# A change to a kernel

A Trainium2 kernel in raw Bass. Each change is traced through the code before it is run; then its result is given, and at the end why.

## The inputs

From the reference program:

~~~python
kernel_name = 'mk_conv_preact_d4_conv_nchw64_r2_b1ac08'
~~~

The reference program's inputs, by name, type and shape:

~~~text
x: float32 [32, 32, 56, 56]
L0_conv_W: float32 [56, 56]
L1_conv_spatial_weight: float32 [25]
L2_conv_w: float32 [1, 1, 3]
L3_conv_temperature: float32 [4, 1, 1]
L3_conv_w_qkv: float32 [160, 32]
L3_conv_w_dw3: float32 [160, 1, 3, 3]
L3_conv_w_dw5: float32 [160, 1, 5, 5]
L3_conv_w_dw7: float32 [160, 1, 7, 7]
L3_conv_w_fuse: float32 [160, 480]
L3_conv_b_fuse: float32 [160]
L3_conv_w_proj: float32 [32, 32]
~~~

## The kernel

This version passes the check below. Parts that the changes do not touch are left out, as marked.

~~~python
from contextlib import ExitStack
from itertools import chain
import numpy as np
import concourse.bass as bass
from concourse import mybir
B, C, H, W = 32, 32, 56, 56
N = H * W
P = 128
TB = P // C
T = B // TB
CS = C // 2
UB = P // CS
U = B // UB
R1 = 2
HP = H + 2 * R1
R3 = 3
WP = W + 2 * R3
XPN = WP * WP + 4
O = 5 * C
NG = 2 * 7
NF = 4
SEG = N // NF
TC = 112
NM = SEG // TC
EPS_GN = 1e-5
NWD = 5
NP = 4
ARENA = 48400
# ... lines 29 to 54 left out
def size(piece):
    return piece[1] * piece[4] * piece[6]
def pair_views(buf, piece, unit):
    base, nb, sb, j0, ng, sg, w, d = piece
    u = unit
    if sg == 0:
        if sb == 0:
            lo = (base + j0) * u
            return buf[:, lo:lo + w * u], buf[:, lo + d * u:lo + (d + w) * u]
        r = buf[:, base * u:(base + nb * sb) * u].rearrange("p (b r) -> p b r", r=sb * u)
        return r[:, :, j0 * u:(j0 + w) * u], r[:, :, (j0 + d) * u:(j0 + d + w) * u]
    if sb == 0:
        r = buf[:, (base + j0) * u:(base + j0 + ng * sg) * u].rearrange(
            "p (g two k) -> p g two k", two=2, k=w * u)
        return r[:, :, 0, :], r[:, :, 1, :]
    r = buf[:, base * u:(base + nb * sb) * u].rearrange("p (b r) -> p b r", r=sb * u)
    r = r[:, :, j0 * u:(j0 + ng * sg) * u].rearrange("p b (g two k) -> p b g two k", two=2, k=w * u)
    return r[:, :, :, 0, :], r[:, :, :, 1, :]
def packed_view(buf, at, piece, unit):
    _, nb, sb, _, ng, sg, w, _ = piece
    r = buf[:, at * unit:(at + size(piece)) * unit]
    if sg == 0:
        return r if sb == 0 else r.rearrange("p (b k) -> p b k", b=nb)
    if sb == 0:
        return r.rearrange("p (g k) -> p g k", g=ng)
    return r.rearrange("p (b g k) -> p b g k", b=nb, g=ng)
def placed(stages):
    out, at = [], 0
    for pieces in stages:
        rows, here = [], 0
        for piece in pieces:
            rows.append((piece, here))
            here += size(piece)
        out.append((at, rows, here))
        at += here
    return out, at
# ... lines 91 to 94 left out
        for piece, at in rows:
# ... lines 96 to 117 left out
def touched(lot):
    base = set()
    for (at, nb, sb, j0, ng, sg, w, d), _ in lot:
        for b in range(nb):
            for g in range(ng):
                for i in range(w):
                    low = at + b * sb + j0 + g * sg + i
                    base |= {low, low + d}
    return base
BIG = 2048
ROW_NET, ROW_PAIRS = placed(network(N))
ROW_LOTS = in_lots([rows for _, rows, _ in ROW_NET])
LAST_LEVEL = next(q for q, (_, rows, _) in enumerate(ROW_NET) if rows[0][0][7] == BIG)
LOT_AT = [(0, max(sum(size(x) for x, _ in first) for first, _ in part))
          for part in (ROW_LOTS[:LAST_LEVEL], ROW_LOTS[LAST_LEVEL:])]
LOT_TMP = max(at + max(sum(size(x) for x, _ in second) for _, second in part)
              for (_, at), part in zip(LOT_AT, (ROW_LOTS[:LAST_LEVEL], ROW_LOTS[LAST_LEVEL:])))
for q, (first, second) in enumerate(ROW_LOTS):
    assert sum(size(x) for x, _ in first + second) == ROW_NET[q][2]
# ... lines 137 to 139 left out
IMG_NET, IMG_PAIRS = placed(network(H))
TMP = max(max(n for _, _, n in ROW_NET), W * max(n for _, _, n in IMG_NET))
HALF_TAPS = [(0, 1), (0, 2)] + [(dh, dw) for dh in (1, 2) for dw in range(-2, 3)]
def tap(dh, dw):
    return (dh + R1) * (2 * R1 + 1) + dw + R1
def program(nc, x, wdct_t, keep, ident_in, same_batch, same_head, shifts, sw, gate_w, temp,
            wqkv, dw3, dw5, dw7, fuse_t, bias_in, proj_t, out):
    f32, u8 = mybir.dt.float32, mybir.dt.uint8
    ALU, ACT, AX = mybir.AluOpType, mybir.ActivationFunctionType, mybir.AxisListType
    ctx = ExitStack()
    with ctx:
        img = nc.dram_tensor("img", (2, B, N), f32).ap()
        ydct = nc.dram_tensor("ydct", (B, 2, N), f32).ap()
        x3d = nc.dram_tensor("x3d", (B * C, N), f32).ap()
        xpad = nc.dram_tensor("xpad", (B * C, XPN), f32).ap()
        prodd = nc.dram_tensor("prodd", (B * C, N), f32).ap()
        rd = nc.dram_tensor("rd", (B * C, N), f32).ap()
        row_masks = nc.dram_tensor("row_masks", (T, P, ROW_PAIRS), u8).ap()
        img_masks = nc.dram_tensor("img_masks", (U * 2, P, IMG_PAIRS * W), u8).ap()
# ... lines 159 to 164 left out
        def sb(name, shape, dt=f32):
            return ctx.enter_context(nc.sbuf_tensor(name, shape, dt))
        arena = sb("arena", [P, ARENA])
        masks = sb("masks", [P, 4, TMP], u8)
# ... lines 169 to 177 left out
        psum = ctx.enter_context(nc.psum_tensor("psum", [P, 8, 512], f32))
        def take(state, cols):
            at = state[0]
            state[0] += cols
            assert state[0] <= ARENA, state
            return arena[:, at:at + cols]
        sems = {}
        def sem(name):
            if name not in sems:
                sems[name] = ctx.enter_context(nc.semaphore(name))
            return sems[name]
        round_done = sem("round_done")
        go = {n: sem("go_" + n) for n in ("pe", "act", "dve", "pool")}
        def end_round(eng, name):
            eng.drain().then_inc(round_done, 1)
            eng.wait_ge(go[name], 1)
            eng.sem_clear(go[name])
        def close_round(sp, used):
            sp.wait_ge(round_done, len(go))
            for s in used:
                sp.sem_clear(s)
            sp.sem_clear(round_done)
            for n in go:
                sp.sem_inc(go[n], 1)
        def newton(link, root, square, spare):
            link(nc.vector.tensor_tensor(spare, root, root, ALU.mult))
            link(nc.vector.scalar_tensor_tensor(out=spare, in0=spare, scalar=-0.5, in1=square,
                                                op0=ALU.mult, op1=ALU.mult))
            link(nc.vector.scalar_tensor_tensor(out=root, in0=spare, scalar=1.5, in1=root,
                                                op0=ALU.add, op1=ALU.mult))
# ... lines 208 to 215 left out
        st = [0]
# ... lines 217 to 225 left out
        NI = 2 * B
# ... lines 227 to 269 left out
            def link(ins):
                done[0] += 1
                ins.then_inc(s_chain, 1)
                dve.wait_ge(s_chain, done[0])
# ... lines 274 to 322 left out
        def setup_scalar(act):
            act.wait_ge(s_sq_in, 1)
            nc.scalar.activation(small[0:NI, 3:4], small[0:NI, 2:3], ACT.Sqrt).then_inc(s_sq_out, 1)
            for i in range(8):
                act.wait_ge(s_dct1, i + 1)
                nc.scalar.activation(imgt[0:H, 8 * i:8 * i + 8, :],
                                     psum[0:H, i % 4, 0:448].rearrange("p (i j) -> p i j", j=W), ACT.Copy).then_inc(s_dct1c, 1)
            for g in range(NG):
                act.wait_ge(s_wmm, g + 1)
                nc.scalar.activation(wt[:, g, :], psum[:, g % 4, 0:O], ACT.Copy).then_inc(s_wcp, 1)
        def setup_tensor(pe):
            pe.wait_ge(s_const, 16 * CONSTS)
# ... lines 335 to 363 left out
        CONSTS = 9 + 2 * 6 + 8 + TB * (1 + NWD)
# ... lines 365 to 373 left out
        st = [a_free]
# ... lines 375 to 377 left out
        rn = take(st, HP * HP).rearrange("p (h w) -> p h w", w=HP)
        EH = H // 2 + R1
        NH = len(HALF_TAPS)
        NT = 2 * NH
# ... lines 382 to 389 left out
        NB = N // TC
# ... lines 391 to 399 left out
        GATE_AT, NORM_AT = 4, 16
        END_SLOTS = 8
        def rect(v, r0, rows, dh, dw):
            return v[:, r0 + dh:r0 + dh + rows, R1 + dw:R1 + dw + W]
        def img3(v):
            return v.rearrange("p (h w) -> p h w", w=W)
# ... lines 406 to 421 left out
            def __init__(self, dve):
                self.dve, self.done, self.norms = dve, 0, 0
            def link(self, ins):
                self.done += 1
                ins.then_inc(a_ch, 1)
                self.dve.wait_ge(a_ch, self.done)
            def moments(self, x):
                for i in range(7):
                    last = nc.vector.bn_stats(stats[:, i, :], x[:, i * 448:(i + 1) * 448])
                self.link(last)
                self.link(nc.vector.bn_aggr(small[:, 0:2], stats[:, :, :].rearrange("p a b -> p (a b)")))
                nc.vector.tensor_scalar_add(small[:, 2:3], small[:, 1:2], EPS_GN).then_inc(a_sqi, 1)
            def normalise(self, dst, x):
                self.norms += 1
                self.dve.wait_ge(a_sqo, self.norms)
                self.link(nc.vector.reciprocal(small[:, 4:5], small[:, 3:4]))
                newton(self.link, small[:, 4:5], small[:, 2:3], small[:, 5:6])
                return nc.vector.tensor_scalar(dst, img3(x), small[:, 0:1], small[:, 4:5], ALU.subtract, ALU.mult)
# ... lines 440 to 504 left out
            def read_half(h):
                dve.wait_ge(a_acc, NH * (h + 1))
                for i in range(4):
                    at = (N // 2) * h + 392 * i
                    last = nc.vector.tensor_tensor(xt[k][:, at:at + 392], xt[k][:, at:at + 392],
                                                   psum[:, i, 0:392], ALU.add)
                last.then_inc(a_half, 1)
# ... lines 512 to 544 left out
        def a_spread_scalar(act):
            for v, out_ in ((nr, wide[0]), (nt, wide[1])):
                nc.scalar.activation(out_, v.unsqueeze(2).to_broadcast([TC, NB * TB, C]), ACT.Copy).then_inc(a_wide, 1)
            for i in range(7):
                act.wait_ge(a_rt, i + 1)
                nc.scalar.activation(rni[:, 8 * i:8 * i + 8, :],
                                     psum[:, i, 0:448].rearrange("p (h w) -> p h w", w=W), ACT.Copy).then_inc(a_rni, 1)
        def a_root_scalar(act, n):
            act.wait_ge(a_sqi, n)
            nc.scalar.activation(small[:, 3:4], small[:, 2:3], ACT.Sqrt).then_inc(a_sqo, 1)
        def a_end_scalar(act):
            a_root_scalar(act, 1)
            act.wait_ge(a_yc, 1)
            nc.scalar.activation(small[:, 13:14], gatep, ACT.Exp, scale=-1.0).then_inc(a_e, 1)
            a_root_scalar(act, 2)
        def a_start_scalar(act, k, norms, taps):
            a_root_scalar(act, norms + 1)
            act.wait_ge(a_norm, 1)
            if taps:
                act.wait_ge(a_acc, NH + 1)
            nc.scalar.activation(img3(g0), xi[k], ACT.Square).then_inc(a_sq, 1)
            act.wait_ge(a_n2, 4)
            nc.scalar.activation(n2, n2p, ACT.Copy).then_inc(a_n2e, 1)
            act.wait_ge(a_n2e, 1)
            nc.scalar.activation(nr, n2, ACT.Sqrt).then_inc(a_nrm, 1)
        def a_gate_tensor(pe):
            pe.wait_ge(a_yv, 1)
            nc.tensor.matmul(gatep, convm[:, :], small[:, 12:13], start=True, stop=True).then_inc(a_yc, 1)
            pe.wait_ge(a_e, 1)
        def a_norm_tensor(pe, part):
            pe.wait_ge(a_sq, 1)
            for k in range(NB * part // 4, NB * (part + 1) // 4):
                last = nc.tensor.matmul(n2p[:, TB * k:TB * k + TB], g0[:, TC * k:TC * k + TC], ones4[:, 0::C],
                                        start=True, stop=True)
            last.then_inc(a_n2, 1)
            if part == 3:
                pe.wait_ge(a_n2e, 1)
# ... lines 582 to 593 left out
            def dots(g):
                pe.wait_ge(a_pr, g + 1)
                if g:
                    pe.wait_ge(a_s, g)
                for i in range(4):
                    n = W * min(8, EH - 8 * i)
                    last = nc.tensor.matmul(psum[:, 4 + i, 0:n], ones4, prd[g % 2][:, 448 * i:448 * i + n],
                                            start=True, stop=True)
                last.then_inc(a_dot, 1)
# ... lines 603 to 628 left out
        def a_init(dve):
            for v in (*xn, *ss):
                nc.vector.memset(v, 0.0)
            nc.vector.memset(rn, 1.0)
            nc.vector.memset(xp, 0.0)
            nc.vector.memset(yt, 1e-8).then_inc(a_init_done, 1)
            dve.wait_ge(a_init_done, 1)
        def a_round_scalar(act, k, ends, starts):
            a_spread_scalar(act)
            if ends:
                a_end_scalar(act)
            if starts:
                a_start_scalar(act, 1 - k, 2 if ends else 0, True)
            end_round(act, "act")
        def a_round_vector(dve, k, ends, starts):
            steps = Chain(dve)
            def beside():
                if ends:
                    yield from a_end_vector(steps, 1 - k)
                else:
                    for _ in range(END_SLOTS):
                        yield
                if starts:
                    yield from a_start_vector(steps, 1 - k)
            a_vector(steps, k, beside())
            end_round(dve, "dve")
        def a_round_tensor(pe, ends, starts):
            a_tensor(pe, ends, starts)
            end_round(pe, "pe")
        def a_round_pool(pool):
            end_round(pool, "pool")
# ... lines 660 to 662 left out
        st = [0]
# ... lines 664 to 667 left out
        SI = len(IMG_NET)
        def turned(v):
            return v.rearrange("p (h w) -> p w h", w=W)
        def b_load(sp, u, dst, loaded):
            for b in range(UB):
                sp.dma_start(dst[CS * b:CS * b + CS, :], xpad_u[u, b, 0:CS]).then_inc(loaded, 16)
        def b_begin(sp):
            b_load(sp, 0, bin_, b_in)
            b_load(sp, 0, bx, b_out)
        def b_sync(sp, u, beside, more=True):
            count = [0] * 4
            for d in range(2):
                for s, (at, _, n) in enumerate(IMG_NET):
                    q = d * SI + s
                    sp.wait_ge(b_mk, q + 1)
                    sp.dma_start(img_masks[2 * u + d, :, at * W:(at + n) * W], masks[:, q % 4, 0:n * W]).then_inc(b_mst[q % 4], 16)
                    count[q % 4] += 1
                    if q == 2:
# ... lines 686 to 698 left out
            for i in range(4):
                sp.wait_ge(b_mst[i], 16 * count[i])
            if not more:
                sp.wait_ge(b_out, 16 * UB)
# ... lines 703 to 717 left out
        def b_scalar(act, beside):
            act.wait_ge(b_in, 16 * UB)
            nc.scalar.activation(img3(bk[0]), bini, ACT.Copy).then_inc(b_cp, 1)
            for d in range(2):
                if d == 1:
                    act.wait_ge(b_hi, SI)
                    act.wait_ge(b_cp, SI + 1)
                    nc.scalar.activation(img3(bk[0]), turned(bk[SI % 2]), ACT.Copy).then_inc(b_cp, 1)
                for s, (_, rows, _) in enumerate(IMG_NET):
                    q = d * SI + s
# ... lines 728 to 742 left out
            act.wait_ge(b_out, 16 * UB)
            nc.scalar.activation(bxi, turned(bk[SI % 2]), ACT.Copy).then_inc(b_xp, 1)
            for _ in beside:
                pass
# ... lines 747 to 765 left out
        st = [0]
# ... lines 767 to 772 left out
        WS_AT = st[0]
        SLOTS = 4
        SR = len(ROW_NET)
        def word(b, w):
            return pay[b].rearrange("p (n w) -> p n w", w=NP)[:, :, w]
        c_in, c_mm, c_ev = [sem("c_in0"), sem("c_in1")], sem("c_mm"), sem("c_ev")
        c_sems = [*c_in, c_mm, c_ev]
        CROWS = 8
        CCH = H // CROWS
        CSPAN = (CROWS + 6) * WP
        C_BANKS = 4
        st = [WS_AT]
# ... lines 785 to 787 left out
            def load(i):
                at = CROWS * WP * chunks[i]
                for b in range(TB):
                    for j in range(4):
                        sp.dma_start(cx[i % 2][b][C * j:C * j + C].rearrange("p h w -> p (h w)"),
                                     xpad_tb[t, b, :, at + j:at + j + CSPAN]).then_inc(c_in[i % 2], 16)
# ... lines 794 to 816 left out
        def c_scalar(act, b, chunks, pace):
# ... lines 818 to 820 left out
            for r in chunks:
                for w in range(NWD):
# ... lines 823 to 827 left out
                    for _ in range(pace):
                        yield
        d_vcp, d_vlo, d_vhi, d_mk = sem("d_vcp"), sem("d_vlo"), sem("d_vhi"), sem("d_mk")
        d_cp, d_lo, d_hi = ([sem(f"d_{n}{k}") for k in range(2)] for n in ("cp", "lo", "hi"))
        d_mst = [sem(f"d_mst{i}") for i in range(4)]
        d_sems = [d_vcp, d_vlo, d_vhi, d_mk, *d_cp, *d_lo, *d_hi, *d_mst]
        def lot_rows(q, k):
            here = LOT_AT[q >= LAST_LEVEL][k]
            for piece, at in ROW_LOTS[q][k]:
                yield piece, at, here
                here += size(piece)
        def wide_mask(q, piece, at):
            n = size(piece)
            return masks[:, q % 4, at:at + n].unsqueeze(2).to_broadcast([P, n, NP])
        def d_sync(sp, t, beside):
            count = [0] * 4
            for q, (at, _, n) in enumerate(ROW_NET):
                sp.wait_ge(d_mk, q + 1)
                sp.dma_start(row_masks[t, :, at:at + n], masks[:, q % 4, 0:n]).then_inc(d_mst[q % 4], 16)
                count[q % 4] += 1
                if q:
                    for _ in range(SLOTS):
                        next(beside, None)
            for _ in beside:
                pass
            for i in range(4):
                sp.wait_ge(d_mst[i], 16 * count[i])
        def d_scalar(act, b, beside):
            def keep_v(q):
                if q:
                    act.wait_ge(d_vhi, q)
                for piece, at in ROW_NET[q][1]:
                    last = nc.scalar.activation(packed_view(vtmp, at, piece, 1), pair_views(vrow[b], piece, 1)[0],
                                                ACT.Copy)
                last.then_inc(d_vcp, 1)
            def keep_pay(q, k):
                if q:
                    act.wait_ge(d_hi[k], q)
                if q == LAST_LEVEL and k == 0:
                    act.wait_ge(d_hi[1], q)
                for piece, _, here in lot_rows(q, k):
                    last = nc.scalar.activation(packed_view(ptmp, here, piece, NP), pair_views(pay[b], piece, NP)[0],
                                                ACT.Copy)
                last.then_inc(d_cp[k], 1)
            keep_v(0)
            keep_pay(0, 0)
            keep_pay(0, 1)
            keep_v(1)
            for s in range(SR):
                if s + 1 < SR:
                    keep_pay(s + 1, 0)
                    keep_pay(s + 1, 1)
                if s + 2 < SR:
                    keep_v(s + 2)
                for _ in range(SLOTS):
                    next(beside, None)
            for _ in beside:
                pass
        def d_vector(dve, b, beside):
            def compare(q):
                dve.wait_ge(d_vcp, q + 1)
                if q >= 4:
                    dve.wait_ge(d_mst[q % 4], 16 * (q // 4))
                for piece, at in ROW_NET[q][1]:
                    last = nc.vector.tensor_tensor(packed_view(masks[:, q % 4, :], at, piece, 1),
                                                   packed_view(vtmp, at, piece, 1), pair_views(vrow[b], piece, 1)[1],
                                                   ALU.is_gt)
                last.then_inc(d_mk, 1)
            def lower_v(q):
                for piece, at in ROW_NET[q][1]:
                    lo, hi = pair_views(vrow[b], piece, 1)
                    last = nc.vector.tensor_tensor(lo, packed_view(vtmp, at, piece, 1), hi, ALU.min)
                last.then_inc(d_vlo, 1)
            def upper_v(q):
                dve.wait_ge(d_vlo, q + 1)
                for piece, at in ROW_NET[q][1]:
                    hi = pair_views(vrow[b], piece, 1)[1]
                    last = nc.vector.tensor_tensor(hi, packed_view(vtmp, at, piece, 1), hi, ALU.max)
                last.then_inc(d_vhi, 1)
            def lower(q, k):
                dve.wait_ge(d_cp[k], q + 1)
                if k == 0:
                    dve.wait_ge(d_mk, q + 1)
                for piece, at, _ in lot_rows(q, k):
                    lo, hi = pair_views(pay[b], piece, NP)
                    last = nc.vector.copy_predicated(lo, wide_mask(q, piece, at), hi)
                last.then_inc(d_lo[k], 1)
            def upper(q, k):
                dve.wait_ge(d_lo[k], q + 1)
                for piece, at, here in lot_rows(q, k):
                    hi = pair_views(pay[b], piece, NP)[1]
                    last = nc.vector.copy_predicated(hi, wide_mask(q, piece, at), packed_view(ptmp, here, piece, NP))
                last.then_inc(d_hi[k], 1)
            compare(0)
            lower_v(0)
            upper_v(0)
            for s in range(SR):
                ahead = s + 1 < SR
                lower(s, 0)
                next(beside, None)
                if ahead:
                    compare(s + 1)
                upper(s, 0)
                next(beside, None)
                lower(s, 1)
                next(beside, None)
                if ahead:
                    lower_v(s + 1)
                upper(s, 1)
                if ahead:
                    upper_v(s + 1)
                next(beside, None)
            for _ in beside:
                pass
        E_ROOT, E_RECIP, E_SCALE, E_TR, E_SEG, E_SEGS, E_OUT, E_NEXT = 8, 14, 16, 24, 8, 40, 76, 68
        E_LAST = E_NEXT + E_OUT + 12
        E_NAMES = ("ssq", "rt", "rn", "sc", "tr", "trc", "a", "am", "ex", "p", "pt", "ptc", "o", "oc", "st", "ch")
        es = {n: sem("e_" + n) for n in E_NAMES}
        e_sems = list(es.values())
        st = [WS_AT]
        ekt = take(st, NF * NM * P).rearrange("p (k m) -> p k m", m=P)
        eo = ekt.rearrange("p k m -> p (k m)")[:, 0:N]
        eqt = [take(st, NM * P).rearrange("p (k m) -> p k m", m=P) for _ in range(2)]
        eam = [take(st, NF * P) for _ in range(2)]
        ept = take(st, NF * NF * P).rearrange("p (k m) -> p k m", m=P)
        ss_c, rt_c, rn_c, sp_c = small[:, 0:8], small[:, 8:16], small[:, 16:24], small[:, 24:32]
        heads = head1[:, :].unsqueeze(1).to_broadcast([P, NF, P])
        K_GROUPS = [[divmod(4 * i + j, NM) for j in range(4)] for i in range(NM)]
        Q_GROUPS = [(0, 1, 2, 3), (4, 5, 6)]
        TRS = len(K_GROUPS) + NF * len(Q_GROUPS)
        def segment(v, boxed, f):
            return v[:, f * SEG:(f + 1) * SEG] if boxed else v.rearrange("p (n f) -> p f n", f=NF)[:, f, :]
        def pay_segment(b, a, i, f):
            if a == 0:
                return pay[b].rearrange("p (f n w) -> p f n w", f=NF, w=NP)[:, f, :, 2 * a + i]
            return pay[b].rearrange("p (n f w) -> p f n w", f=NF, w=NP)[:, f, :, 2 * a + i]
        def out1_segment(b, boxed, f):
            if boxed:
                return pay[b].rearrange("p (f n w) -> p f n w", f=NF, w=NP)[:, f, :, 0]
            return pay[b].rearrange("p (n f w) -> p f n w", f=NF, w=NP)[:, f, :, 0]
        class Pace:
            def __init__(self):
                self.at = 0
            def to(self, slot):
                while self.at < slot:
                    self.at += 1
                    yield
        def e_sync(sp, t):
            pace = Pace()
            yield from pace.to(E_LAST)
            sp.wait_ge(es["oc"], 16)
            sp.dma_start(prod_t[t], eo).then_inc(es["st"], 16)
            sp.wait_ge(es["st"], 16)
        def e_scalar(act, b):
            e, pace = es, Pace()
            def keys(a, g):
                n = TRS * a + g
                act.wait_ge(e["tr"], n + 1)
                nc.scalar.activation(ekt[0:TC, 4 * g:4 * g + 4, :],
                                     psum[0:TC, n % 2, 0:512].rearrange("p (a m) -> p a m", m=P),
                                     ACT.Copy).then_inc(e["trc"], 1)
            def queries(a, f, g):
                n = TRS * a + len(K_GROUPS) + 2 * f + g
                act.wait_ge(e["tr"], n + 1)
                if g == 0 and NF * a + f >= 2:
                    act.wait_ge(e["a"], NF * a + f - 1)
                m = Q_GROUPS[g]
                nc.scalar.activation(eqt[f % 2][0:TC, m[0]:m[-1] + 1, :],
                                     psum[0:TC, n % 2, 0:P * len(m)].rearrange("p (a m) -> p a m", m=P),
                                     ACT.Copy).then_inc(e["trc"], 1)
            def weights(a, f):
                n = NF * a + f
                act.wait_ge(e["pt"], n + 1)
                if a and f == 0:
                    act.wait_ge(e["o"], 8)
                nc.scalar.activation(ept[:, 4 * f:4 * f + 4, :],
                                     psum[:, 4 + n % 2, :].rearrange("p (a m) -> p a m", m=P),
                                     ACT.Copy).then_inc(e["ptc"], 1)
            for a in range(2):
                base = E_NEXT * a
                for n in range(2 * NF):
                    yield from pace.to(base + n)
                    if a and n == NF:
                        weights(0, NF - 1)
                    i, f = 1 - n // NF, n % NF
                    if n or a:
                        act.wait_ge(e["ssq"], 2 * NF * a + n)
                    nc.scalar.activation(ekt[:, 0:NM, :].rearrange("p k m -> p (k m)")[:, 0:SEG], pay_segment(b, a, i, f),
                                         ACT.Square, accum_out=ss_c[:, n:n + 1]).then_inc(e["ssq"], 1)
                yield from pace.to(base + E_ROOT)
                act.wait_ge(e["ssq"], 2 * NF * (a + 1))
                nc.scalar.activation(rt_c, ss_c, ACT.Sqrt).then_inc(e["rt"], 1)
                if a:
                    for n in range(8):
                        yield from pace.to(base + E_ROOT + n)
                        act.wait_ge(e["o"], n + 1)
                        nc.scalar.activation(out1_segment(b, True, n // 2)[:, 392 * (n % 2):392 * (n % 2) + 392],
                                             psum[:, 6 + n % 2, 0:392], ACT.Copy).then_inc(e["oc"], 1)
                for n in range(2 * NF):
                    yield from pace.to(base + E_SCALE + n)
                    i, f = 1 - n // NF, n % NF
                    if n == 0:
                        act.wait_ge(e["rn"], a + 1)
                    v = pay_segment(b, a, i, f)
                    ins = nc.scalar.activation(v, v, ACT.Copy, scale=rn_c[:, n:n + 1])
                    if f == NF - 1:
                        ins.then_inc(e["sc"], 1)
                for g in range(len(K_GROUPS)):
                    yield from pace.to(base + E_TR + g)
                    keys(a, g)
# ... lines 1038 to 1041 left out
                for f in range(NF):
                    n = NF * a + f
                    yield from pace.to(base + E_SEGS + E_SEG * f)
                    if f:
                        weights(a, f - 1)
                    act.wait_ge(e["am"], n + 1)
                    nc.scalar.activation(eam[n % 2], eam[n % 2], ACT.Exp, scale=tempc[:, 0:1]).then_inc(e["ex"], 1)
                    if f + 2 < NF:
                        for g in range(2):
# ... lines 1051 to 1055 left out
        def e_vector(dve, b):
            e, pace = es, Pace()
            done = [0]
            def link(ins):
                done[0] += 1
                ins.then_inc(e["ch"], 1)
                dve.wait_ge(e["ch"], done[0])
            for a in range(2):
                base = E_NEXT * a
                yield from pace.to(base + E_RECIP)
                dve.wait_ge(e["rt"], a + 1)
                link(nc.vector.tensor_scalar_max(rt_c, rt_c, 1e-12))
                link(nc.vector.reciprocal(rn_c, rt_c))
                newton(link, rn_c, ss_c, sp_c)
                nc.vector.tensor_scalar_min(rn_c, rn_c, 1e12).then_inc(e["rn"], 1)
                for f in range(NF):
                    n = NF * a + f
                    w = eam[n % 2]
                    yield from pace.to(base + E_SEGS + E_SEG * f)
                    dve.wait_ge(e["a"], n + 1)
                    if n >= 2:
                        dve.wait_ge(e["pt"], n - 1)
                    w3 = w.rearrange("p (a m) -> p a m", m=P)
                    nc.vector.tensor_tensor(w3, psum[:, 2 + n % 2, :].rearrange("p (a m) -> p a m", m=P), heads,
                                            ALU.mult).then_inc(e["am"], 1)
                    yield from pace.to(base + E_SEGS + E_SEG * f + E_SEG - 2)
                    dve.wait_ge(e["ex"], n + 1)
                    link(nc.vector.tensor_tensor(w3, w3, heads, ALU.mult))
                    link(nc.vector.tensor_reduce(small[:, 48:49], w, AX.X, ALU.add))
                    link(nc.vector.tensor_scalar_add(small[:, 49:50], small[:, 48:49], 1.0))
                    link(nc.vector.reciprocal(small[:, 50:51], small[:, 49:50]))
                    nc.vector.tensor_scalar_mul(w, w, small[:, 50:51]).then_inc(e["p"], 1)
            dve.wait_ge(e["oc"], 8)
            for n in range(8):
                yield from pace.to(E_NEXT + E_OUT + n)
                dve.wait_ge(e["o"], 9 + n)
                f, h = n // 2, n % 2
                nc.vector.tensor_tensor(segment(eo, False, f)[:, 392 * h:392 * h + 392], psum[:, 6 + n % 2, 0:392],
                                        out1_segment(b, False, f)[:, 392 * h:392 * h + 392],
                                        ALU.mult).then_inc(e["oc"], 1)
        def e_tensor(pe, b):
            e = es
            kt = ekt.rearrange("p (f m) c -> p f m c", m=NM)
            for a in range(2):
                count = [TRS * a]
                def turn(i, blocks):
                    n = count[0]
                    if n >= 2:
                        pe.wait_ge(e["trc"], n - 1)
                    for j, (f, m) in enumerate(blocks):
                        last = nc.tensor.transpose(psum[0:TC, n % 2, P * j:P * j + P],
                                                   pay_segment(b, a, i, f)[:, TC * m:TC * m + TC], ident[:, :])
                    last.then_inc(e["tr"], 1)
                    count[0] += 1
                def queries(f):
                    for ms in Q_GROUPS:
                        turn(0, [(f, m) for m in ms])
                def scores(f):
                    n = NF * a + f
                    pe.wait_ge(e["trc"], TRS * a + len(K_GROUPS) + 2 * (f + 1))
                    if n >= 2:
                        pe.wait_ge(e["am"], n - 1)
                    for m in range(NM):
                        last = nc.tensor.matmul(psum[:, 2 + n % 2, :], eqt[f % 2][0:TC, m, :],
                                                kt[0:TC, :, m, :], start=(m == 0), stop=(m == NM - 1))
                    last.then_inc(e["a"], 1)
                pe.wait_ge(e["sc"], 2 * a + 1)
                for blocks in K_GROUPS:
                    turn(1, blocks)
                pe.wait_ge(e["sc"], 2 * a + 2)
                queries(0)
                queries(1)
                scores(0)
                for f in range(NF):
                    n = NF * a + f
                    if f + 1 < NF:
                        scores(f + 1)
                    if f + 2 < NF:
                        queries(f + 2)
                    pe.wait_ge(e["p"], n + 1)
                    if n >= 2:
                        pe.wait_ge(e["ptc"], n - 1)
                    for g in range(NF):
                        last = nc.tensor.transpose(psum[:, 4 + n % 2, P * g:P * g + P],
                                                   eam[n % 2][:, P * g:P * g + P], ident[:, :])
                    last.then_inc(e["pt"], 1)
                pe.wait_ge(e["ptc"], NF * (a + 1))
                for n in range(8):
                    f, h = n // 2, n % 2
                    if 8 * a + n >= 2:
                        pe.wait_ge(e["oc"], 8 * a + n - 1)
                    for g in range(NF):
                        last = nc.tensor.matmul(psum[:, 6 + n % 2, 0:392], ept[:, 4 * f + g, :],
                                                segment(vrow[b], a == 0, g)[:, 392 * h:392 * h + 392],
                                                start=(g == 0), stop=(g == NF - 1))
                    last.then_inc(e["o"], 1)
            pe.wait_ge(e["oc"], 16)
        f_st = [sem("f_st0"), sem("f_st1")]
        f_mld = [[sem(f"f_mld{w}{i}") for i in range(4)] for w in range(2)]
# ... lines 1155 to 1159 left out
        st = [NWD * N + NP * (N + LOT_TMP)]
# ... lines 1161 to 1163 left out
        def undoing(net, unit, where):
            return [(where, at * unit, n * unit) for at, _, n in reversed(net)]
        def load_mask(sp, order, w, q):
            where, at, n = order[q]
            sp.dma_start(fm[w][q % 4][:, 0:n], where[w][:, at:at + n]).then_inc(f_mld[w][q % 4], 16)
        def back_masks(sp, order):
            for q in range(len(order)):
                for w in range(2):
                    if q >= 4:
                        sp.wait_ge(f_hi[w], q - 3)
                        load_mask(sp, order, w, q)
                yield
        def renew_masks(sp, w, stages, order):
            sp.wait_ge(f_hi[w], stages)
            for ld in f_mld[w]:
                sp.sem_clear(ld)
            if order:
                for q in range(4):
                    load_mask(sp, order, w, q)
        def back_scalar(act, net, unit, bufs, tmps, ready, q0=0):
            for i, (_, rows, _) in enumerate(reversed(net)):
                q = q0 + i
                for w in range(2):
                    if i == 0:
                        ready(act, w)
                    if q:
                        act.wait_ge(f_hi[w], q)
                    for piece, at in rows:
                        last = nc.scalar.activation(packed_view(tmps[w], at, piece, unit),
                                                    pair_views(bufs[w], piece, unit)[0], ACT.Copy)
                    last.then_inc(f_cp[w], 1)
# ... lines 1195 to 1211 left out
        st = [NWD * N]
# ... lines 1213 to 1232 left out
        def tile_of(w):
            return uw.rearrange("p (n w) -> p n w", w=NP)[:, :, w]
        def u_first_sync(sp):
            pace = Pace()
            for w in range(NP):
                if w >= 2:
                    yield from pace.to(8 + 12 * w)
                    sp.wait_ge(u_in, w - 1)
                sp.dma_start(uws[w % 2], prod_t4[0, w]).then_inc(u_ld[w], 16)
        def u_first_scalar(act):
            pace = Pace()
            for w in range(NP):
                yield from pace.to(12 + 12 * w)
                act.wait_ge(u_ld[w], 16)
                nc.scalar.activation(tile_of(w), uws[w % 2], ACT.Copy).then_inc(u_in, 1)
        def u_sync(sp, r, beside):
            for i in range(SR):
# ... lines 1250 to 1252 left out
                for w in range(NP):
                    sp.dma_start(masks[:, w, 0:n], row_masks_t4[r, w, :, at:at + n]).then_inc(u_raw, 16)
                for _ in range(SLOTS):
                    next(beside, None)
# ... lines 1257 to 1282 left out
        def u_scalar(act, r, beside):
            def braid(i):
                act.wait_ge(u_raw, 16 * NP * (i + 1))
                if i >= 3:
                    act.wait_ge(u_hi[0], i - 2)
                n = ROW_NET[SR - 1 - i][2]
                nc.scalar.activation(um[i % 3][:, 0:NP * n].rearrange("p (n w) -> p w n", w=NP), masks[:, :, 0:n],
                                     ACT.Copy).then_inc(u_mk, 1)
            def keep(i, k):
                q = SR - 1 - i
                if i:
                    act.wait_ge(u_hi[k], i)
                    if q == LAST_LEVEL - 1 or k == 0:
                        act.wait_ge(u_hi[1 - k], i)
                for piece, _, here in lot_rows(q, k):
                    last = nc.scalar.activation(packed_view(utmp, here, piece, NP), pair_views(uw, piece, NP)[0],
                                                ACT.Copy)
                last.then_inc(u_cp[k], 1)
# ... lines 1301 to 1320 left out
            for n in range(7 * NP):
# ... lines 1322 to 1326 left out
                nc.scalar.activation(u_pr[w % 2][:, 448 * i:448 * i + 448], psum[:, n % 8, 0:448],
                                     ACT.Copy).then_inc(u_ev, 1)
        def u_vector(dve, beside):
            def move(i, k, side):
                q = SR - 1 - i
                for piece, at, here in lot_rows(q, k):
                    lo, hi = pair_views(uw, piece, NP)
                    mask = packed_view(um[i % 3], at, piece, NP)
                    if side:
                        last = nc.vector.copy_predicated(hi, mask, packed_view(utmp, here, piece, NP))
                    else:
                        last = nc.vector.copy_predicated(lo, mask, hi)
                return last
# ... lines 1340 to 1358 left out
        def u_tensor(pe):
            pe.wait_ge(u_hi[0], SR)
            pe.wait_ge(u_hi[1], SR)
            for n in range(7 * NP):
                w, i = n // 7, n % 7
                if n >= 8:
                    pe.wait_ge(u_ev, n - 7)
                nc.tensor.matmul(psum[:, n % 8, 0:448], projm[:, :], tile_of(w)[:, 448 * i:448 * i + 448],
                                 start=True, stop=True).then_inc(u_mm, 1)
        g_ld = [sem("g_ld0"), sem("g_ld1")]
        st = [0]
        gin = [take(st, N) for _ in range(2)]
        gx = [take(st, N) for _ in range(2)]
        st = [NWD * N]
# ... lines 1373 to 1378 left out
        def g_load(sp, r):
            for w in range(2):
                for b in range(UB):
                    sp.dma_start(gin[w][CS * b:CS * b + CS, :], rd_r[r, w, b, 0:CS]).then_inc(g_ld[w], 16)
        def g_order(r):
            return [x for d in (1, 0) for x in undoing(IMG_NET, W, [img_masks_r[r, 0, d], img_masks_r[r, 1, d]])]
        def g_begin(sp):
            for w in range(2):
                for q in range(4):
                    load_mask(sp, g_order(0), w, q)
# ... lines 1389 to 1408 left out
        def g_scalar(act):
            for w in range(2):
                act.wait_ge(g_ld[w], 16 * UB)
                nc.scalar.activation(img3(gw[0][w]), turned(gin[w]), ACT.Copy).then_inc(f_turn, 1)
            back_scalar(act, IMG_NET, W, gw[0], gtmp, lambda a, w: a.wait_ge(f_turn, w + 1))
            for w in range(2):
                act.wait_ge(f_hi[w], SI)
                nc.scalar.activation(img3(gw[1][w]), turned(gw[0][w]), ACT.Copy).then_inc(f_turn, 1)
            back_scalar(act, IMG_NET, W, gw[1], gtmp, lambda a, w: a.wait_ge(f_turn, w + 3), q0=SI)
        def g_vector(dve):
            back_vector(dve, IMG_NET, W, gw[0], gtmp)
            back_vector(dve, IMG_NET, W, gw[1], gtmp, q0=SI)
            dve.wait_ge(f_x, 16 * 2 * UB)
            for w in range(2):
                dve.wait_ge(f_hi[w], 2 * SI)
                nc.vector.tensor_tensor(gx[w], gx[w], gw[1][w], ALU.add).then_inc(f_add, 1)
        block = ctx.enter_context(nc.Block())
        GR = U // 2
        CHUNKS = range(CCH)
        C_FIRST = [(0, 1, 2), (3, 4), (5, 6)]
# ... lines 1429 to 1589 left out
def kernel(**inputs):
# ... lines 1591 to 1599 left out
    arrays = {
# ... lines 1601 to 1609 left out
        "temp": np.tile(np.repeat(f["L3_conv_temperature"].reshape(4), 8), TB).reshape(P, 1),
# ... lines 1611 to 1620 left out
    for name, a in arrays.items():
        a = np.ascontiguousarray(a)
        given[f"in_{name}"] = a
        args.append(nc.dram_tensor(f"in_{name}", a.shape, mybir.dt.from_np(a.dtype), kind="ExternalInput").ap())
    args.append(nc.dram_tensor("out_0", (B * C, N), mybir.dt.float32, kind="ExternalOutput").ap())
# ... lines 1626 to 1629 left out
~~~

## The check

Each version is built for the chip and then run in the instruction-level simulator with its race detector on. The run must end, and the outputs must be finite and agree with the reference within bounds. A version can fail by a data race, a semaphore race, a deadlock, NaN or inf, wrong values, a read of memory that it has not written, or a refusal by the build. The simulator fills memory that was never written with NaN and refuses most reads of bytes that still belong to an earlier tile.

## Change 1, to the kernel above

~~~diff
--- before.py
+++ after.py
@@ -831,6 +831,17 @@
         d_cp, d_lo, d_hi = ([sem(f"d_{n}{k}") for k in range(2)] for n in ("cp", "lo", "hi"))
         d_mst = [sem(f"d_mst{i}") for i in range(4)]
         d_sems = [d_vcp, d_vlo, d_vhi, d_mk, *d_cp, *d_lo, *d_hi, *d_mst]
+        pmask = psum[:, 4:8, :].rearrange("p k n -> p (k n)")
+        d_mcp = sem("d_mcp")
+        d_sems.append(d_mcp)
+        def mask_copy(act, q):
+            act.wait_ge(d_mk, q + 1)
+            if q >= 4:
+                act.wait_ge(d_mst[q % 4], 16 * (q // 4))
+            n = ROW_NET[q][2]
+            nc.scalar.activation(masks[:, q % 4, 0:n], pmask[:, 0:n], ACT.Copy).then_inc(d_mcp, 1)
+        def bits(at, piece):
+            return packed_view(pmask.bitcast(mybir.dt.uint32), at, piece, 1)
         def lot_rows(q, k):
             here = LOT_AT[q >= LAST_LEVEL][k]
             for piece, at in ROW_LOTS[q][k]:
@@ -838,11 +849,11 @@
                 here += size(piece)
         def wide_mask(q, piece, at):
             n = size(piece)
-            return masks[:, q % 4, at:at + n].unsqueeze(2).to_broadcast([P, n, NP])
+            return pmask.bitcast(mybir.dt.uint32)[:, at:at + n].unsqueeze(2).to_broadcast([P, n, NP])
         def d_sync(sp, t, beside):
             count = [0] * 4
             for q, (at, _, n) in enumerate(ROW_NET):
-                sp.wait_ge(d_mk, q + 1)
+                sp.wait_ge(d_mcp, q + 1)
                 sp.dma_start(row_masks[t, :, at:at + n], masks[:, q % 4, 0:n]).then_inc(d_mst[q % 4], 16)
                 count[q % 4] += 1
                 if q:
@@ -872,13 +883,12 @@
             keep_v(0)
             keep_pay(0, 0)
             keep_pay(0, 1)
-            keep_v(1)
             for s in range(SR):
+                mask_copy(act, s)
                 if s + 1 < SR:
+                    keep_v(s + 1)
                     keep_pay(s + 1, 0)
                     keep_pay(s + 1, 1)
-                if s + 2 < SR:
-                    keep_v(s + 2)
                 for _ in range(SLOTS):
                     next(beside, None)
             for _ in beside:
@@ -886,10 +896,11 @@
         def d_vector(dve, b, beside):
             def compare(q):
                 dve.wait_ge(d_vcp, q + 1)
-                if q >= 4:
-                    dve.wait_ge(d_mst[q % 4], 16 * (q // 4))
+                if q:
+                    dve.wait_ge(d_hi[0], q)
+                    dve.wait_ge(d_hi[1], q)
                 for piece, at in ROW_NET[q][1]:
-                    last = nc.vector.tensor_tensor(packed_view(masks[:, q % 4, :], at, piece, 1),
+                    last = nc.vector.tensor_tensor(packed_view(pmask, at, piece, 1),
                                                    packed_view(vtmp, at, piece, 1), pair_views(vrow[b], piece, 1)[1],
                                                    ALU.is_gt)
                 last.then_inc(d_mk, 1)
@@ -907,7 +918,7 @@
             def lower(q, k):
                 dve.wait_ge(d_cp[k], q + 1)
                 if k == 0:
-                    dve.wait_ge(d_mk, q + 1)
+                    dve.wait_ge(d_mcp, q + 1)
                 for piece, at, _ in lot_rows(q, k):
                     lo, hi = pair_views(pay[b], piece, NP)
                     last = nc.vector.copy_predicated(lo, wide_mask(q, piece, at), hi)
@@ -918,30 +929,23 @@
                     hi = pair_views(pay[b], piece, NP)[1]
                     last = nc.vector.copy_predicated(hi, wide_mask(q, piece, at), packed_view(ptmp, here, piece, NP))
                 last.then_inc(d_hi[k], 1)
-            compare(0)
-            lower_v(0)
-            upper_v(0)
             for s in range(SR):
-                ahead = s + 1 < SR
+                compare(s)
+                lower_v(s)
+                upper_v(s)
+                next(beside, None)
                 lower(s, 0)
                 next(beside, None)
-                if ahead:
-                    compare(s + 1)
                 upper(s, 0)
                 next(beside, None)
                 lower(s, 1)
                 next(beside, None)
-                if ahead:
-                    lower_v(s + 1)
                 upper(s, 1)
-                if ahead:
-                    upper_v(s + 1)
-                next(beside, None)
             for _ in beside:
                 pass
         E_ROOT, E_RECIP, E_SCALE, E_TR, E_SEG, E_SEGS, E_OUT, E_NEXT = 8, 14, 16, 24, 8, 40, 76, 68
         E_LAST = E_NEXT + E_OUT + 12
-        E_NAMES = ("ssq", "rt", "rn", "sc", "tr", "trc", "a", "am", "ex", "p", "pt", "ptc", "o", "oc", "st", "ch")
+        E_NAMES = ("ssq", "rt", "rn", "sc", "tr", "trc", "a", "am", "ex", "p", "o", "oc", "st", "ch")
         es = {n: sem("e_" + n) for n in E_NAMES}
         e_sems = list(es.values())
         st = [WS_AT]
@@ -954,7 +958,8 @@
         heads = head1[:, :].unsqueeze(1).to_broadcast([P, NF, P])
         K_GROUPS = [[divmod(4 * i + j, NM) for j in range(4)] for i in range(NM)]
         Q_GROUPS = [(0, 1, 2, 3), (4, 5, 6)]
-        TRS = len(K_GROUPS) + NF * len(Q_GROUPS)
+        TRS = len(K_GROUPS) + NF * len(Q_GROUPS) + NF
+        Q_AT, P_AT = (7, 9, 11, 14), (13, 16, 17, 18)
         def segment(v, boxed, f):
             return v[:, f * SEG:(f + 1) * SEG] if boxed else v.rearrange("p (n f) -> p f n", f=NF)[:, f, :]
         def pay_segment(b, a, i, f):
@@ -987,7 +992,7 @@
                                      psum[0:TC, n % 2, 0:512].rearrange("p (a m) -> p a m", m=P),
                                      ACT.Copy).then_inc(e["trc"], 1)
             def queries(a, f, g):
-                n = TRS * a + len(K_GROUPS) + 2 * f + g
+                n = TRS * a + Q_AT[f] + g
                 act.wait_ge(e["tr"], n + 1)
                 if g == 0 and NF * a + f >= 2:
                     act.wait_ge(e["a"], NF * a + f - 1)
@@ -996,13 +1001,13 @@
                                      psum[0:TC, n % 2, 0:P * len(m)].rearrange("p (a m) -> p a m", m=P),
                                      ACT.Copy).then_inc(e["trc"], 1)
             def weights(a, f):
-                n = NF * a + f
-                act.wait_ge(e["pt"], n + 1)
+                n = TRS * a + P_AT[f]
+                act.wait_ge(e["tr"], n + 1)
                 if a and f == 0:
                     act.wait_ge(e["o"], 8)
                 nc.scalar.activation(ept[:, 4 * f:4 * f + 4, :],
-                                     psum[:, 4 + n % 2, :].rearrange("p (a m) -> p a m", m=P),
-                                     ACT.Copy).then_inc(e["ptc"], 1)
+                                     psum[:, n % 2, :].rearrange("p (a m) -> p a m", m=P),
+                                     ACT.Copy).then_inc(e["trc"], 1)
             for a in range(2):
                 base = E_NEXT * a
                 for n in range(2 * NF):
@@ -1022,7 +1027,7 @@
                         yield from pace.to(base + E_ROOT + n)
                         act.wait_ge(e["o"], n + 1)
                         nc.scalar.activation(out1_segment(b, True, n // 2)[:, 392 * (n % 2):392 * (n % 2) + 392],
-                                             psum[:, 6 + n % 2, 0:392], ACT.Copy).then_inc(e["oc"], 1)
+                                             psum[:, 2 + n % 2, 0:392], ACT.Copy).then_inc(e["oc"], 1)
                 for n in range(2 * NF):
                     yield from pace.to(base + E_SCALE + n)
                     i, f = 1 - n // NF, n % NF
@@ -1074,7 +1079,7 @@
                     yield from pace.to(base + E_SEGS + E_SEG * f)
                     dve.wait_ge(e["a"], n + 1)
                     if n >= 2:
-                        dve.wait_ge(e["pt"], n - 1)
+                        dve.wait_ge(e["tr"], TRS * ((n - 2) // NF) + P_AT[(n - 2) % NF] + 1)
                     w3 = w.rearrange("p (a m) -> p a m", m=P)
                     nc.vector.tensor_tensor(w3, psum[:, 2 + n % 2, :].rearrange("p (a m) -> p a m", m=P), heads,
                                             ALU.mult).then_inc(e["am"], 1)
@@ -1090,7 +1095,7 @@
                 yield from pace.to(E_NEXT + E_OUT + n)
                 dve.wait_ge(e["o"], 9 + n)
                 f, h = n // 2, n % 2
-                nc.vector.tensor_tensor(segment(eo, False, f)[:, 392 * h:392 * h + 392], psum[:, 6 + n % 2, 0:392],
+                nc.vector.tensor_tensor(segment(eo, False, f)[:, 392 * h:392 * h + 392], psum[:, 2 + n % 2, 0:392],
                                         out1_segment(b, False, f)[:, 392 * h:392 * h + 392],
                                         ALU.mult).then_inc(e["oc"], 1)
         def e_tensor(pe, b):
@@ -1112,7 +1117,7 @@
                         turn(0, [(f, m) for m in ms])
                 def scores(f):
                     n = NF * a + f
-                    pe.wait_ge(e["trc"], TRS * a + len(K_GROUPS) + 2 * (f + 1))
+                    pe.wait_ge(e["trc"], TRS * a + Q_AT[f] + 2)
                     if n >= 2:
                         pe.wait_ge(e["am"], n - 1)
                     for m in range(NM):
@@ -1133,19 +1138,21 @@
                     if f + 2 < NF:
                         queries(f + 2)
                     pe.wait_ge(e["p"], n + 1)
-                    if n >= 2:
-                        pe.wait_ge(e["ptc"], n - 1)
+                    m = count[0]
+                    assert m == TRS * a + P_AT[f]
+                    pe.wait_ge(e["trc"], m - 1)
                     for g in range(NF):
-                        last = nc.tensor.transpose(psum[:, 4 + n % 2, P * g:P * g + P],
+                        last = nc.tensor.transpose(psum[:, m % 2, P * g:P * g + P],
                                                    eam[n % 2][:, P * g:P * g + P], ident[:, :])
-                    last.then_inc(e["pt"], 1)
-                pe.wait_ge(e["ptc"], NF * (a + 1))
+                    last.then_inc(e["tr"], 1)
+                    count[0] += 1
+                pe.wait_ge(e["trc"], TRS * (a + 1))
                 for n in range(8):
                     f, h = n // 2, n % 2
                     if 8 * a + n >= 2:
                         pe.wait_ge(e["oc"], 8 * a + n - 1)
                     for g in range(NF):
-                        last = nc.tensor.matmul(psum[:, 6 + n % 2, 0:392], ept[:, 4 * f + g, :],
+                        last = nc.tensor.matmul(psum[:, 2 + n % 2, 0:392], ept[:, 4 * f + g, :],
                                                 segment(vrow[b], a == 0, g)[:, 392 * h:392 * h + 392],
                                                 start=(g == 0), stop=(g == NF - 1))
                     last.then_inc(e["o"], 1)
~~~

### Trace

1. The diff in order.
- It adds `pmask`, which is PSUM banks 4 to 7 as 2048 fp32 columns. It also adds semaphore `d_mcp` (appended to `d_sems`), `mask_copy` on ScalarE and an unused `bits`.
- `wide_mask` now reads `pmask` as uint32. `d_sync` waits on `d_mcp`.
- `d_scalar` drops the early `keep_v(1)`, puts `mask_copy(act, s)` first and moves `keep_v(s + 1)` into the step.
- `compare` writes `pmask` and waits on both `d_hi`. Its `d_mst` wait moves to ScalarE. `lower` waits on `d_mcp`.
- The VectorE loop has no lookahead and its four beside slots move.
- `pt` and `ptc` go. `TRS` grows by 4, and `Q_AT` and `P_AT` number the turns.
- Probability transposes use banks 0 and 1. Output matmuls and their readers use banks 2 and 3.

2. Size and legality of `pmask`. A level of the 3136-element network has at most 1568 disjoint pairs, and 4 x 512 = 2048 columns hold them. `compare` writes fp32 to PSUM, a 4-byte dtype, from two SBUF inputs. In `copy_predicated(lo, mask, hi)` only the mask comes from PSUM, so the limit of one PSUM tensor input holds. Values 1.0 and 0.0 seen as uint32 are 0x3f800000 and 0, so the predicate is nonzero or zero. Does any operand cross a bank? `pmask[:, 0:n]` does when n exceeds 512. The Trainium skill ("Advanced Engine Details and Errata") allows one instruction to read several PSUM banks. For a VectorE write across banks it gives no refusal, so a little doubt stays.

3. Is the mask written before each read? In step s, `compare(s)` increments `d_mk` to s+1. ScalarE waits `d_mk, q + 1`, reads `pmask`, writes `masks[:, q % 4, 0:n]` and raises `d_mcp` to s+1. `lower(s, 0)` waits `d_mcp, q + 1`, which carries `d_mk` with it. The two `upper` calls and `lower(s, 1)` come later on the same queue. The removed `d_mk` wait is covered.

4. Could `compare(s+1)` overwrite a mask still in use, or collide with ScalarE? At s=1 it waits `d_hi[0] >= 1` and `d_hi[1] >= 1`, so `upper(0, 0)` and `upper(0, 1)` are complete. Each `upper` waited on its `d_lo`, so both lowers are complete. `lower(0, 0)` had waited for `d_mcp >= 1`, so the ScalarE read of banks 4 to 7 had ended. The same holds at the last s.

5. Staging buffer and store. `mask_copy(4)` waits `d_mst[0] >= 16`, the store of q=0. Store q is issued only after `d_mcp >= q+1`, so the second increment of a `d_mst` cannot precede the wait for the first. SP finally waits `16 * count[i]`. The u8 value is 1 or 0 as before.

6. `vrow` and `vtmp`. `keep_v(s+1)` waits `d_vhi >= s+1`, after `upper_v(s)` has read `vtmp`. `compare(s+1)` waits `d_vcp >= s+2`, which follows that. `lower_v` writes only lo while `compare` reads hi, and `upper_v` waits on `d_vlo`. This is the order the old prologue had for q=0.

7. Does the sort deadlock? At s=0 ScalarE has done `keep_v(0)` and both `keep_pay(0)`. VectorE does `compare(0)`, the value moves, then waits for `d_mcp` 1, which needs only `d_mk` 1. ScalarE then needs `d_vhi` 1 for `keep_v(1)`, and `d_hi` 1 for `keep_pay(1)`; both come from VectorE in step 0. At a middle s, `lower(s, k)` needs `keep_pay(s, k)`, issued in ScalarE step s-1. The last step skips the keeps. No cycle here.

8. Interleaving with attention. All four VectorE slots 4s to 4s+3 now precede `upper(s, 1)`, while ScalarE runs its slots 4s to 4s+3 after `keep_pay(s+1, 1)`, which waits for `upper(s, 1)`. So a VectorE slot may not need a ScalarE slot of the same step. Formerly slot 4s+3 was exempt. Dependences:
- `rt`: ScalarE slot 8 (step 2), VectorE slot 14 (step 3). For a=1: 76 (step 19) and 82 (step 20).
- `ex`: ScalarE slot 40 (step 10), VectorE slot 46 (step 11). The spacing is the same for 48 to 54, 56 to 62 and 64 to 70; with base 68 = 4 x 17 the remainders repeat.
- The output loop at 144+n has 147 at remainder 3. It waits `o` 12, whose matmul waits `oc` 10, raised by VectorE itself.
None of these becomes circular.

9. Turn numbering. PE: keys 0 to 6, queries(0) 7, 8, queries(1) 9, 10. f=0: queries(2) 11, 12, then P at 13. f=1: queries(3) 14, 15, P 16. f=2: P 17. f=3: P 18. The total is 7+8+4 = 19, matching `Q_AT`, `P_AT` and `TRS`. ScalarE must copy in that order: `weights(a, f - 1)` stands ahead of the queries for f+2, giving 13 before 14, 15, then 16, 17. `weights(0, 3)` is at slot 72 as 18. The place of `weights(1, 3)` and of the query slots is in left-out lines.

10. Banks 0 and 1. Turn m waits `trc >= m - 1`, so turn m-2, the same bank, is copied. For a=1, turn 19 uses bank 1 and PE has already waited for `trc` 19. Turn 15 needs `trc` 14, which is `weights(0)` at ScalarE slot 48, needing P at 13, needing `p` 1 from VectorE slot 46. P at 18 needs `trc` 17, which is turn 16 copied at slot 56. `scores(3)` needs `trc` 16 and VectorE slot 64 needs `scores(3)`; copies 14 and 15 belong to the ScalarE f=1 pass, from slot 48. No cycle shows.

11. Banks 2 and 3. The first output matmuls of a=0 follow PE's wait `p >= 4`, which is later than `am` 4, so scores are read. For a=1, does `scores(0)` write bank 2 before output 6 is copied? PE waits `sc >= 3`. Those scale instructions sit at slots 84 onward, behind all eight output copies at 76 to 83 on ScalarE, a strict FIFO. The second outputs follow `p >= 8`. `eam` reuse at n=2 waits `tr` 14, at n=4 `tr` 17, at n=5 `tr` 18, each the end of the transpose reading that buffer.

12. SP slots. `d_sync` with q runs slots 4(q-1) onward after `d_mcp` q+1, that is after ScalarE step q-1 has run the same slots. A convolution load at SP slot x must therefore serve a ScalarE slot in a later step than x // 4. Loads are double buffered and each chunk takes five words of paced evacuation, but the slots in `c_sync` are left out, and so is the bank index in `c_tensor`. `C_BANKS = 4` is the only printed indication that banks 4 to 7 are free there. `e_sync` only stores at the end and no ScalarE slot waits on it.

13. Semaphores. `d_mcp` is in `d_sems`, and SP waits for its final count. One name is added and two removed; printed lines use no `pt` or `ptc` any more.

14. The printed lines show no fault. The riskiest new access is `compare(s+1)` writing banks 4 to 7, closed by `dve.wait_ge(d_hi[1], q)` with `dve.wait_ge(d_mcp, q + 1)` in `lower`. What remains is the later SP slots against hidden loads and the PSUM mask operand at the build. The forecast is a pass.

Verdict before the run: it passes the check (chance of passing: 80 in 100).

### Result

The version passed the check. It also gave the right result on a Trainium2 chip.

## Why change 1 passed

A near version failed with a data race:

~~~text
PsumBankConflict: PSUM bank conflict (core 0): DVE READ(psum) and the earlier Activation READ(psum) both use PSUM bank 4, partitions 0-31, and nothing orders them: the earlier instruction is Activation instruction #746 and engine DVE is only synchronized with Activation instructions through #744.
Prior Instruction I-6216 : ACT Activation wait:S[d_mk]>=1 out=[dt.uint8@masks_set:[[6272, 128], [1, 1568]]] in=[dt.float32@psum_set+2048:[[4096, 128], [1, 1568]], 0, 1, 0] func=ActivationFunctionType.Copy  update:S[d_mcp]++1
[cut]
~~~

From that version to this one:

~~~diff
--- before.py
+++ after.py
@@ -898,5 +898,6 @@
                 dve.wait_ge(d_vcp, q + 1)
                 if q:
-                    dve.wait_ge(d_mcp, q)
+                    dve.wait_ge(d_hi[0], q)
+                    dve.wait_ge(d_hi[1], q)
                 for piece, at in ROW_NET[q][1]:
                     last = nc.vector.tensor_tensor(packed_view(pmask, at, piece, 1),
@@ -918,5 +919,5 @@
                 dve.wait_ge(d_cp[k], q + 1)
                 if k == 0:
-                    dve.wait_ge(d_mk, q + 1)
+                    dve.wait_ge(d_mcp, q + 1)
                 for piece, at, _ in lot_rows(q, k):
                     lo, hi = pair_views(pay[b], piece, NP)
~~~

After `compare(s)`, ScalarE's `mask_copy` reads `pmask` (banks 4 to 7), and VectorE's `lower(s, 0)` reads some of the same banks as its predicate. Both only read, yet the PSUM page of the Trainium skill counts reads by two engines in one bank and quadrant as a collision. That rule decides the case, and the message applies it.

In the near version `lower` waited `d_mk, q + 1`. That wait proves the mask was written, but `mask_copy(0)` waits for the same `d_mk` value, so both readers could start together. The message names Activation #746 (`wait:S[d_mk]>=1`, `update:S[d_mcp]++1`) in bank 4, with DVE synchronized only through #744. The part shown does not include the DVE instruction; the first `lower` predicate read is the likely one.

Here `dve.wait_ge(d_mcp, q + 1)` in `lower` holds that read until the copy has finished. `lower(s, 1)` and both `upper` calls stand behind it. `compare(s + 1)` waits on `d_hi[0]` and `d_hi[1]`, and each chain passes through that `lower`. ScalarE's read and VectorE's predicate reads are thus both over before the banks are rewritten. What those two waits prevent on their own was not run. The run on the chip gave the right result.

The trace in hindsight. Steps 3 and 4 decided it: `lower` waits for `d_mcp`, and the `d_hi` chain carries that wait to the next `compare`. Step 3 treats the wait as cover for a mask not yet written. Neither step says that two reads of one bank collide, which is the near version's fault, and step 14 puts the main risk on the `compare` write.

Step 11 is false in "at n=4 `tr` 17, at n=5 `tr` 18": `P_AT` plus 1 gives 17 at n=3, 18 at n=4 and 19 at n=5. The reuse stays safe.

Step 8 leaves out VectorE's waits on `a` and `tr`. Steps 9, 10 and 12 rest partly on left-out lines. The pass settles the build doubt of step 2 and the load doubt of step 12.

To carry over. When a mask or other operand moves into PSUM and two engines read it, check that a wait orders the two reads for each bank and quadrant. A wait on the writer alone does not do this.
